# A change to a kernel

A Trainium2 kernel in raw Bass. Each change is traced through the code before it is run; then its result is given, and at the end why.

## The inputs

From the reference program:

~~~python
kernel_name = 'mk_prb_d2_jaxref_r8_587b2d'
~~~

The reference program's inputs, by name, type and shape:

~~~text
L0_attn_query: float32 [4, 1024, 128]
L0_attn_key: float32 [4, 256, 128]
L0_attn_value: float32 [4, 256, 128]
L0_attn_in_proj_weight: float32 [384, 128]
L0_attn_out_proj_weight: float32 [128, 128]
L0_ffn_w_gate: float32 [352, 128]
L0_ffn_w_up: float32 [352, 128]
L0_ffn_w_down: float32 [128, 352]
L1_attn_Wq: float32 [128, 128]
L1_attn_Wk: float32 [128, 128]
L1_attn_Wv: float32 [128, 128]
L1_attn_Wo: float32 [128, 128]
L1_attn_bo: float32 [128]
L1_attn_Wconv: float32 [128, 128, 3]
L1_ffn_gate_w: float32 [128, 8]
L1_ffn_bias: float32 [8]
L1_ffn_up_w: float32 [8, 128, 512]
L1_ffn_up_b: float32 [8, 512]
L1_ffn_down_w: float32 [8, 512, 128]
L1_ffn_down_b: float32 [8, 128]
L1_ffn_sw_up: float32 [128, 512]
L1_ffn_sb_up: float32 [512]
L1_ffn_sw_down: float32 [512, 128]
L1_ffn_sb_down: float32 [128]
~~~

## The kernel

This version passes the check below. Parts that the changes do not touch are left out, as marked.

~~~python
from contextlib import ExitStack
import concourse.bass as bass
from concourse import mybir
ALU = mybir.AluOpType
ACT = mybir.ActivationFunctionType
F32 = mybir.dt.float32
BF16 = mybir.dt.bfloat16
F32R = mybir.dt.float32r
I32 = mybir.dt.int32
U32 = mybir.dt.uint32
AX = mybir.AxisListType
P = 128
B, T, E = 4, 1024, 128
H, D = 16, 8
TILES = B * T // P
CHUNK = 512
CHUNKS = B * T // CHUNK
CT = CHUNK // P
# ... lines 19 to 22 left out
EXPERTS, HID = 8, 512
HT = HID // P
# ... lines 25 to 35 left out
START = 1
# ... lines 37 to 42 left out
COUNTS = {
# ... lines 44 to 47 left out
    "ffn": """
        operand_cleared gate_up_done silu_done hidden_steps magic_done hq_ready hq_turned hqt_copied down_done y_added""",
    "attention": """
        banks_filled banks_read split_steps maxima_stored scores_t_ready
        exp_done unseen_zeroed pv_done v_staged o_copied inverse_done""",
    "between": """
        o_staged o_turned ot_copied projected x_added stats_done moment_steps root_steps xn_ready
        xn_turned xnt_copied rows_kept xnt_saved q_projected q_copied split_steps q_stored logits_done conv_done
        conv_copied k_projected k_copied v_projected v_copied k_stored router_steps sigmoid_done
        conv_split""",
    "plan": """
# ... lines 59 to 65 stand in the diff
SLOT_TILES = (B * T * TOPK - EXPERTS) // CHUNK + EXPERTS
SLOTS = SLOT_TILES * CHUNK
ROW = E + 2
NOWHERE = 1 << 24
HALF = HT * P
BLOCK = 4 * HALF
CUTS = 2 * (EXPERTS + 1)
BATCH_CUTS = CUTS // (B - 1)
BATCH_SENDS = TOPK * TILES // B
SENDS_EACH = BATCH_SENDS // GROUPS
WR, XR, YR = 4, 6, 4
EARLY = 2
# ... lines 78 to 83 left out
def fp4_scales(eng, x, amax, scale, inverse, step, base, scale_free=None):
    eng.tensor_reduce(amax, x, AX.X, ALU.max, apply_absolute_value=True).then_inc(step, 1)
    eng.wait_ge(step, base + 1)
    if scale_free is not None:
        eng.wait_ge(*scale_free)
    eng.tensor_scalar(scale, amax, 1.0 / 6.0, 1e-12, ALU.mult, ALU.max).then_inc(step, 1)
# ... lines 90 to 92 left out
    eng.tensor_scalar(inverse, amax, 1.0 - 2.0 ** -23, None, ALU.mult).then_inc(step, 1)
    eng.wait_ge(step, base + 4)
def fp4_round(eng, x, v, m, inverse, step, base):
    wide = [x.shape[0], x.shape[1], FPB]
    eng.tensor_tensor(v, x, inverse.unsqueeze(2).broadcast_to(wide), ALU.mult).then_inc(step, 1)
# ... lines 98 to 100 left out
    eng.tensor_scalar(m, m, 1.0, MAGIC, ALU.max, ALU.mult).then_inc(step, 1)
    eng.wait_ge(step, base + 3)
    eng.tensor_tensor(v, v, m, ALU.add).then_inc(step, 1)
# ... lines 104 to 107 left out
def moments(dve, stats, mean, var, tmp, step, base):
    n_half = P // 2
    dve.tensor_tensor(mean, stats[:, :, 1], stats[:, :, 4], ALU.add).then_inc(step, 1)
    dve.tensor_tensor(tmp, stats[:, :, 1], stats[:, :, 4], ALU.subtract).then_inc(step, 1)
    dve.tensor_tensor(var, stats[:, :, 2], stats[:, :, 5], ALU.add).then_inc(step, 1)
    dve.wait_ge(step, base + 3)
    dve.tensor_scalar(mean, mean, 0.5, None, ALU.mult).then_inc(step, 1)
    dve.scalar_tensor_tensor(tmp, tmp, 0.25, tmp, ALU.mult, ALU.mult).then_inc(step, 1)
    dve.wait_ge(step, base + 5)
    dve.scalar_tensor_tensor(var, var, 1.0 / (2 * n_half), tmp, ALU.mult, ALU.add).then_inc(step, 1)
def split_parts(pool, x, rest, parts, step, base, passed):
    pool.tensor_scalar(parts[:, 0, :], x, 1.0, 0.0, ALU.mult, ALU.add).then_inc(step, 1)
# ... lines 120 to 122 left out
    pool.tensor_scalar(parts[:, 1, :], rest, 1.0, 0.0, ALU.mult, ALU.add).then_inc(step, 1)
# ... lines 124 to 154 left out
def first_projection(nc, io, sb, dram):
    with ExitStack() as ctx:
        def tmp(name, shape, dt=F32):
            return ctx.enter_context(nc.sbuf_tensor(name, shape, dt))
        def sem(name):
            return ctx.enter_context(nc.semaphore(name))
        def bank(name):
            return ctx.enter_context(nc.psum_tensor(name, [P, 512], F32))
# ... lines 163 to 166 left out
        NB = CHUNK // FPB
        xn = [tmp(f"n_xn{i}", [P, CHUNK]) for i in range(2)]
        xv, xm, xq = (tmp(n, [P, CHUNK]) for n in ("n_v", "n_m", "n_xq"))
        am, sc, inv = (tmp(n, [P, NB]) for n in ("n_am", "n_sc", "n_inv"))
# ... lines 171 to 182 left out
        BT = T // P
        s = sb["counts"]["project"]
        blocks = lambda a: a[:, :].rearrange("p (a b) -> p a b", b=FPB)
        X = sb["x"]
        block = ctx.enter_context(nc.Block())
        @block.sync
        def _(sp):
            x_view = io["x"].rearrange("b (g p) e -> p (b g) e", p=P)
            for b in range(B):
                tiles = slice(b * T // P, (b + 1) * T // P)
                sp.dma_start(X[:, tiles, :], x_view[:, tiles, :]).then_inc(x_in[b], 16)
                if b == 0:
                    sp.dma_start(sb["wqkv"][:, :], io["wqkv"]).then_inc(qkv_in, 16)
# ... lines 196 to 206 left out
        def _(pool):
            def root(b):
                tiles = slice(b * BT, (b + 1) * BT)
                pool.wait_ge(moment_steps, 6 * (b + 1))
                pool.tensor_scalar(var[:, tiles], var[:, tiles], 1.0, EPS, ALU.mult, ALU.add).then_inc(root_steps, 1)
# ... lines 212 to 238 left out
            pool.iota(sb["iota8i"][:, :], [[1, EXPERTS]], base=0, channel_multiplier=0).then_inc(built, 1)
            pool.iota(sb["home"][:, :, :], [[B * T, TOPK], [P, TILES]], base=0, channel_multiplier=1).then_inc(built, 1)
            pool.iota(sb["firsts_i"][:, :], [[CHUNK, SLOT_TILES]], base=0, channel_multiplier=0).then_inc(built, 1)
# ... lines 242 to 252 left out
            pool.memset(sb["empty_row"][:, E:E + 1].bitcast(I32), NOWHERE).then_inc(shaped, 1)
            pool.affine_select(out=sb["earlier"][:, :], in_=sb["earlier"][:, :], compare_op=ALU.is_ge, fill=0.0,
                               base=-1, pattern=[[1, P]], channel_multiplier=-1).then_inc(shaped, 1)
            pool.affine_select(out=sb["upto"][:, :, :], in_=sb["upto"][:, :, :], compare_op=ALU.is_ge, fill=0.0,
                               base=0, pattern=[[1, EXPERTS], [-1, EXPERTS]], channel_multiplier=0).then_inc(shaped, 1)
# ... lines 258 to 261 left out
        def _(dve):
            def statistics(b):
                tiles = slice(b * BT, (b + 1) * BT)
                dve.wait_ge(x_in[b], 16)
                for g in range(b * BT, (b + 1) * BT):
                    dve.bn_stats(stats[:, g, :], X[:, g, :]).then_inc(stats_done, 1)
                dve.wait_ge(stats_done, (b + 1) * BT)
                moments(dve, stats[:, tiles, :], sb["mean"][:, tiles], var[:, tiles], mtmp[:, tiles], moment_steps, 6 * b)
            def normalise(n):
# ... lines 271 to 275 left out
                for t in range(CT):
                    g = n * CT + t
                    dve.tensor_scalar(xn[n % 2][:, t * P:(t + 1) * P], X[:, g, :], sb["mean"][:, g:g + 1],
                                      sb["rstd"][:, g:g + 1], ALU.subtract, ALU.mult).then_inc(s["xn_ready"], 1)
            dve.memset(flat, 0.0).then_inc(w_zero, 1)
            def weights():
# ... lines 282 to 305 left out
        def _(pe):
# ... lines 307 to 320 left out
            def project(n):
# ... lines 322 to 324 left out
                for i, done in enumerate(("q_projected", "k_projected")):
                    pe.matmul(p_qk[n % 2][i][:, :], sb["wqkv"][:, i * E:(i + 1) * E], xnt[:, :],
                              start=True, stop=True, skip_group_check=True).then_inc(s[done], 1)
# ... lines 328 to 334 left out
            def take_off(n, part, copied):
                for i in range(2):
                    pe.wait_ge(s[copied], 2 * n + i + 1)
                    pe.matmul(p_qk[n % 2][i][:, :], sb["minus_identb"][:, :], parts[n % 2][i][:, part, :],
                              start=False, stop=True, skip_group_check=True).then_inc(s["rests_done"], 1)
            def turn_weights():
                pe.wait_ge(w_step, 10)
                pe.wait_ge(s["v_copied"], CHUNKS)
# ... lines 343 to 372 left out
        def _(act):
# ... lines 374 to 412 left out
            act.dma_start(flat[:, 6 * P:6 * P + INNER], io["w_down"]).then_inc(w_in, 16)
# ... lines 414 to 427 left out
def quantised_ffn(nc, sb, dram):
    with ExitStack() as ctx:
        def tmp(name, shape, dt=F32):
            return ctx.enter_context(nc.sbuf_tensor(name, shape, dt))
        def bank(name):
            return ctx.enter_context(nc.psum_tensor(name, [P, 512], F32))
        NB = INNER // FPB
# ... lines 435 to 439 left out
        am, inv = (tmp(n, [P, 2 * NB]) for n in ("f_am", "f_inv"))
# ... lines 441 to 455 left out
        def _(sp):
            store_qk(sp, sb, dram, CHUNKS - 1, 1)
            for par in range(2):
                sp.wait_ge(sb["counts"]["project"][f"q_stored{par}"], STORES * CHUNKS // 2)
                sp.wait_ge(sb["counts"]["project"][f"k_stored{par}"], STORES * CHUNKS // 2)
# ... lines 461 to 477 left out
        def _(pe):
# ... lines 479 to 496 left out
            def down(i):
# ... lines 498 to 508 left out
                last.then_inc(s["down_done"], 1)
# ... lines 510 to 518 left out
        def _(act):
# ... lines 520 to 526 left out
            def copy(i):
                if i >= 2:
                    act.wait_ge(s["down_done"], START + i - 1)
# ... lines 530 to 543 left out
            def add(i):
                act.wait_ge(s["down_done"], START + i + 1)
# ... lines 546 to 560 left out
        def _(dve):
            step = s["hidden_steps"]
            wide = [P, 2 * NB, FPB]
            def scale(i):
                if i:
                    dve.wait_ge(step, scaled(i - 1, QUOTIENT))
                for u in range(2):
                    dve.wait_ge(s["silu_done"], START + 2 * i + u + 1)
                    dve.tensor_tensor(flat(h)[:, u * INNER:(u + 1) * INNER], act_gate[:, u * INNER:(u + 1) * INNER],
                                      p_up[u][:, 0:INNER], ALU.mult).then_inc(step, 1)
# ... lines 571 to 577 left out
                dve.tensor_tensor(v, h[:, :, :], inv[:, :].unsqueeze(2).broadcast_to(wide), ALU.mult).then_inc(step, 1)
                dve.wait_ge(step, scaled(i, QUOTIENT))
                dve.tensor_scalar(m.bitcast(I32), v.bitcast(I32), EXPONENT, None, ALU.bitwise_and).then_inc(step, 1)
            def quantise(i):
                v, m = flat(hv[i % 2]), flat(hm[i % 2])
                dve.wait_ge(s["magic_done"], START + i + 1)
                dve.scalar_tensor_tensor(v, m, MAGIC, v, ALU.add, ALU.add).then_inc(step, 1)
                dve.wait_ge(step, rounded(i, ROUNDED))
                dve.scalar_tensor_tensor(v, v, -MAGIC, m, ALU.add, ALU.subtract).then_inc(step, 1)
# ... lines 587 to 591 left out
class Geometry:
    def __init__(self, layer):
        self.layer = layer
# ... lines 595 to 624 left out
    def order(self):
# ... lines 626 to 640 left out
        turns, outs, emptied, sums_free, before = [], [], [], 0, None
        while sums < units * S or outs:
            n, k, half = pairs // (2 * S), pairs // 2 % S, pairs % 2
            at = n + steps_share[k]
# ... lines 645 to 689 left out
            if what == "pair":
# ... lines 691 to 696 left out
                order.append(("pair", n, k, half))
# ... lines 698 to 700 left out
            if what == "weigh":
                pe = start + weigh_pe[sums % S]
                sums_end[sums] = pe + 2 * PASS_US
                m, st = sums // S, self.steps[sums % S]
                order.append(("weigh", m, sums % S, 0))
                if st["last"]:
                    act = sums_free = copied_end[m, st["c"]] = max(act, sums_end[sums]) + 4 * REDUCE_US
                    order.append(("end", m, st["c"], 0))
                    outs.append((m, st["c"]))
                sums += 1
            before = what
        return order
def counted_before(layer):
    geo = Geometry(0)
    units = B * GROUPS
    ends = T // CHUNK * units
    uses = sum(what in BANK_USES for what, *_ in geo.order())
    layer0 = dict(banks_filled=uses, banks_read=uses, split_steps=units * geo.split, maxima_stored=16 * units, scores_t_ready=2 * units * geo.S,
# ... lines 719 to 724 stand in the diff
    v_all = sb[f"v{layer}"]
    mask_s = [sb["mask_s0"][:, :]] if layer == 0 else [sb["mask_s1"][:, r, :] for r in range(STRIDE)]
    with ExitStack() as ctx:
        def tmp(name, shape, dt=F32):
            return ctx.enter_context(nc.sbuf_tensor(f"a{layer}_{name}", shape, dt))
        def sem(name):
            return ctx.enter_context(nc.semaphore(f"a{layer}_{name}"))
# ... lines 732 to 739 left out
        p_s = [ctx.enter_context(nc.psum_tensor(f"a{layer}_ps{i}", [P, 512], F32)) for i in range(BANKS)]
        p_st = [ctx.enter_context(nc.psum_tensor(f"a{layer}_pst{i}", [P, 2, 512], F32)) for i in range(2)]
        p_o = ctx.enter_context(nc.psum_tensor(f"a{layer}_po", [P, 512], F32))
        s, since = sb["counts"]["attention"], counted_before(layer)
        e = sb["counts"]["experts"]
        if layer == 0:
            raw = [tmp(f"raw{i}", [P, HALF]) for i in range(2)]
# ... lines 747 to 757 left out
        def cut_store(sp, b, i):
            sp.wait_ge(e["cut_done"], START + 2 * (BATCH_CUTS * b + i + 1))
            where = dram["weights"][b * BATCH_CUTS + i, :, :]
            sp.dma_start(where, parts[i % 2][:, :, :].rearrange("p a h -> p (a h)").bitcast(F32)).then_inc(e[f"cut_stored{i % 2}"], 16)
        def cut(pool, b, i):
            at = BATCH_CUTS * b + i
            wait_apart(pool, sb["raw_in"][i % 2], 16 * (BATCH_CUTS // 2 * b + i // 2 + 1), sb["passed"])
            wait_apart(pool, e[f"cut_stored{i % 2}"], START + 16 * (BATCH_CUTS // 2 * b + i // 2), sb["passed"])
            pool.tensor_scalar(parts[i % 2][:, 0, :], raw[i % 2][:, :], 1.0, 0.0, ALU.mult, ALU.add)\
                .then_inc(e["cut_done"], 1)
            pool.wait_ge(e["cut_done"], START + 2 * at + 1)
# ... lines 769 to 771 left out
        def _(sp):
            if layer == 1:
                store_q1(sp, sb, dram, B - 1, 1)
                store_k1(sp, sb, dram, B - 1)
                sp.wait_ge(sb["counts"]["between"]["q_stored"], START + STORES * CHUNKS)
                sp.wait_ge(sb["counts"]["between"]["k_stored"], START + STORES * B)
            use = 0
            for what, n, k, part in order:
                if what == "end" and layer == 0 and n < (B - 1) * GROUPS:
# ... lines 781 to 784 left out
                        if i < BATCH_CUTS and ends != 1:
                            raw_load(sp, b, i)
                if what == "turn_max":
                    sp.wait_ge(s["banks_read"], read(use))
                    sp.dma_start(sb["qp"][n % GROUPS][KROWS:KROWS + PARTS, :, :].rearrange("r j t -> r (j t)"),
                                 top_rows[:, :]).then_inc(s["maxima_stored"], 16)
                if what == "next_load":
# ... lines 792 to 797 stand in the diff
                kt, full = geo.key_tiles, geo.keys // P
                f0 = n % GROUPS * GH * D
                v0 = n // GROUPS * kt
                dst = sb["vh"][n % 2]
                last = pool.tensor_copy(dst[:, 0:full, :, 0:D],
                                        v_all[:, v0:v0 + full, f0:f0 + GH * D]
                                        .rearrange("p k (j d) -> p k j d", d=D))
# ... lines 805 to 811 left out
            def zero_unseen(n, k, half):
# ... lines 813 to 816 left out
                pool.affine_select(out=seen, in_=seen, compare_op=ALU.is_ge, fill=0.0, base=m0,
                                   pattern=[[0, 2], [1, mw]], channel_multiplier=-1 if layer == 0 else -STRIDE)\
                    .then_inc(s["unseen_zeroed"], 1)
            def send_row(at):
                choice, t = at // TILES, at % TILES
                if t == 0:
                    pool.wait_ge(sb["later_in"], 16 * (sb["later_loads"] + 4))
                    if choice:
                        pool.wait_ge(sb["rows_sent"], 16 * TILES * choice)
# ... lines 826 to 845 left out
        def _(pe):
# ... lines 847 to 850 left out
            def fill(n, k, use):
                f, slot = geo.fills[k], n % GROUPS
                if k == 0:
                    pe.wait_ge(sb["loaded"][slot], 16 * LOADS * (layer * B + n // GROUPS + 1))
# ... lines 855 to 878 left out
            def pair(n, k, half):
# ... lines 880 to 892 left out
            def weigh(n, k):
# ... lines 894 to 899 left out
                if st["mask"]:
                    pe.wait_ge(s["unseen_zeroed"], since["unseen_zeroed"] + 2 * (M * n + geo.masked.index(k) + 1))
                for j in range(GH):
                    last = pe.matmul(p_o[VW * j:VW * (j + 1), st["off"]:CHUNK], sb["vh"][n % 2][0:st["rows"], st["kt"], j, :],
                                     probs[local % RING][0:st["rows"], j, st["off"]:CHUNK],
                                     start=st["first"], stop=st["last"], tile_position=(0, VW * j),
                                     skip_group_check=True)
# ... lines 907 to 942 left out
        def _(dve):
# ... lines 944 to 946 left out
            def fill(n, k, use):
# ... lines 948 to 952 left out
                dve.tensor_reduce(out, scores, AX.X, ALU.max).then_inc(s["banks_read"], 1)
            def tail(n, use):
                base = geo.split * n
                top = tops[n % 2]
# ... lines 957 to 965 left out
                dve.scalar_tensor_tensor(top_rest[:, :, :], top[:, :, :], -1.0, top_parts[:, 0, :, :],
                                         ALU.mult, ALU.subtract).then_inc(s["split_steps"], 1)
# ... lines 968 to 1006 left out
def set_rows(pool, sb, choice):
    p = sb["counts"]["plan"]
    pool.tensor_copy(sb["rows"][:, :, E:E + 1].bitcast(I32), sb["home"][:, choice, :].unsqueeze(2)).then_inc(p["rows_set"], 1)
    pool.tensor_copy(sb["rows"][:, :, E + 1:E + 2], sb["gates"][:, :, choice].unsqueeze(2)).then_inc(p["rows_set"], 1)
    pool.wait_ge(p["rows_set"], START + 2 * choice + 2)
def between_layers(nc, sb, dram):
    BT = T // P
    KT = -(-KEYS1 // P)
    with ExitStack() as ctx:
        def tmp(name, shape, dt=F32):
            return ctx.enter_context(nc.sbuf_tensor("b_" + name, shape, dt))
        def bank(name):
            return ctx.enter_context(nc.psum_tensor("b_" + name, [P, 512], F32))
# ... lines 1020 to 1026 left out
        top, where = tmp("top", [P, BT, 8]), tmp("where", [P, BT, 8], U32)
# ... lines 1028 to 1030 left out
        upto, ends, base = tmp("upto", [P, EXPERTS, EXPERTS]), tmp("ends", [P, EXPERTS]), tmp("base", [P, EXPERTS])
# ... lines 1032 to 1034 left out
        p_t, p_y, p_xn, p_q, p_r, p_c, p_k, p_v = (bank(n) for n in "pt py pxn pq pr pc pk pv".split())
# ... lines 1036 to 1038 left out
        X = sb["x"]
# ... lines 1040 to 1051 left out
        def _(pool):
            def root(n):
                wait_apart(pool, s["moment_steps"], START + 6 * (n + 1), sb["passed"])
                pool.tensor_scalar(var[:, :], var[:, :], 1.0, EPS, ALU.mult, ALU.add).then_inc(s["root_steps"], 1)
# ... lines 1056 to 1089 left out
        def _(pe):
            def turn_o(n):
                pe.wait_ge(s["o_staged"], START + n + 1)
                pe.wait_ge(s["ot_copied"], START + n)
                for t in range(CT):
                    last = pe.transpose(p_t[:, t * P:(t + 1) * P], o_st[:, t * P:(t + 1) * P], sb["ident"][:, :])
                last.then_inc(s["o_turned"], 1)
            def project(n):
                pe.wait_ge(s["ot_copied"], START + n + 1)
                pe.wait_ge(s["x_added"], START + n)
# ... lines 1100 to 1102 left out
                last.then_inc(s["projected"], 1)
# ... lines 1104 to 1139 left out
            def rank():
                groups = (TILES + 1) * EXPERTS
                pe.wait_ge(s["router_steps"], START + RS * B)
                pe.wait_ge(s["x_added"], START + CHUNKS)
# ... lines 1144 to 1156 left out
        def _(act):
            def copy_o(n):
                act.wait_ge(s["o_turned"], START + n + 1)
                act.wait_ge(s["projected"], START + n)
                act.activation(o_t[:, :], p_t[:, :], ACT.Copy).then_inc(s["ot_copied"], 1)
# ... lines 1162 to 1197 left out
        def _(dve):
            def stage_o(n):
                dve.wait_ge(s["o_turned"], START + n)
# ... lines 1201 to 1204 left out
                dve.tensor_copy(sb["big"][:, bass.ds(n * CHUNK, CHUNK)],
                                xnt[:, c * CHUNK:(c + 1) * CHUNK]).then_inc(s["xnt_saved"], 1)
            def normalise(n, beside):
                tiles = bass.ds(n * CT, CT)
                dve.wait_ge(s["projected"], START + n + 1)
                dve.tensor_tensor(X[:, tiles, :], X[:, tiles, :], p_y[:, :].rearrange("p (t e) -> p t e", e=E), ALU.add)\
                    .then_inc(s["x_added"], 1)
                wait_apart(dve, s["x_added"], START + n + 1, sb["passed"])
# ... lines 1213 to 1236 left out
            def batch(b):
# ... lines 1238 to 1243 left out
                for t in range(BT):
                    dve.max(top[:, t, :], sig[:, t, :]).then_inc(step, 1)
                wait_apart(dve, step, START + base + 1 + BT, sb["passed"])
                for t in range(BT):
                    dve.max_index(where[:, t, :], top[:, t, :], sig[:, t, :]).then_inc(step, 1)
                at = base + 1 + 2 * BT
                dve.wait_ge(step, START + at)
                dve.tensor_copy(where_f[:, :, :], where[:, :, 0:2]).then_inc(step, 1)
                dve.tensor_tensor(den[:, :], top[:, :, 0], top[:, :, 1], ALU.add).then_inc(step, 1)
                dve.wait_ge(step, START + at + 2)
                wide = [P, BT, EXPERTS]
                iota = sb["iota8"][:, :].unsqueeze(1).broadcast_to(wide)
                tiles = bass.ds(b * BT, BT)
# ... lines 1257 to 1259 left out
                dve.tensor_scalar(den[:, :], den[:, :], 1e-6, None, ALU.add).then_inc(step, 1)
                wait_apart(dve, step, START + at + 5, sb["passed"])
                dve.reciprocal(den[:, :], den[:, :]).then_inc(step, 1)
                dve.tensor_tensor(sb["hot_sum"][:, tiles, :], hot, hot2, ALU.add).then_inc(step, 1)
                dve.wait_ge(step, START + at + 7)
                dve.tensor_tensor(sb["gates"][:, tiles, :], top[:, :, 0:TOPK],
                                  den[:, :].unsqueeze(2).broadcast_to([P, BT, TOPK]), ALU.mult).then_inc(step, 1)
            def place_tokens():
# ... lines 1268 to 1272 left out
                dve.tensor_scalar(counted[:, :], totals, float(CHUNK - 1), None, ALU.add).then_inc(step, 1)
# ... lines 1274 to 1278 left out
                dve.tensor_tensor(upto[:, :, :], sb["upto"][:, :, :],
                                  spread[:, :].unsqueeze(1).broadcast_to([P, EXPERTS, EXPERTS]), ALU.mult).then_inc(step, 1)
                dve.wait_ge(step, START + 4)
                dve.tensor_reduce(ends[:, :], upto[:, :, :], AX.X, ALU.add).then_inc(step, 1)
# ... lines 1283 to 1290 left out
                dve.tensor_reduce(expert_f[:, :], passed_by[:, :, :], AX.X, ALU.add).then_inc(step, 1)
                dve.wait_ge(step, START + 9)
                for i in range(TOPK):
                    dve.tensor_tensor(chosen[:, i, :, :], sb["hot"][:, i, :, :], place[:, :, :], ALU.mult).then_inc(step, 1)
                dve.tensor_scalar(sb["expert_of"][:, :], expert_f[:, :], float(EXPERTS - 1), None, ALU.min).then_inc(step, 1)
                dve.wait_ge(step, START + 12)
                dve.tensor_reduce(slot_f[:, :, :], chosen[:, :, :, :], AX.X, ALU.add).then_inc(step, 1)
                dve.wait_ge(step, START + 13)
                dve.tensor_copy(sb["slots"][:, :, :], slot_f[:, :, :]).then_inc(step, 1)
            dve.memset(sb["hot_sum"][:, TILES:TILES + 1, :], 0.0)
# ... lines 1301 to 1304 left out
def experts(nc, sb, dram, io, out):
    JOBS = CHUNKS + SLOT_TILES
    UPS = JOBS * HT
    BEHIND = 3
    with ExitStack() as ctx:
        def tmp(name, shape, dt=F32):
            return ctx.enter_context(nc.sbuf_tensor("e_" + name, shape, dt))
        def bank(name):
            return ctx.enter_context(nc.psum_tensor("e_" + name, [P, 512], F32))
        UR, RR, HR = 2, 3, 4
        x_parts = [[tmp(f"x{part}{i}", [P, CHUNK], F32R) for part in "ht"] for i in range(2)]
# ... lines 1316 to 1342 stand in the diff
            return j - EARLY if EARLY <= j < EARLY + SLOT_TILES else None
        def shared_chunk(j):
            if slot_tile(j) is not None or j >= JOBS:
                return None
            return j if j < EARLY else j - SLOT_TILES
        def shared_job(n):
            return n if n < EARLY else n + SLOT_TILES
        def weights(j):
            r = slot_tile(j)
            return shared_w if r is None else slot_w[r % WR]
        def biases(j):
            r = slot_tile(j)
            return shared_b if r is None else slot_b[r % WR]
        def run(step):
            for m in range(HT * (JOBS + 1) + 1):
                step(m, m // HT, m % HT)
        @block.sync
        def _(sp):
            def load_weights(r):
                if r >= WR:
                    sp.wait_ge(s["down_done"], START + HT * (EARLY + r - WR + 1))
                    sp.wait_ge(s["sums_read"], START + EARLY + r - WR + 1)
                expert = sp.value_load(sb["expert_of"][0:1, r:r + 1], min_val=0, max_val=EXPERTS - 1)
                sp.dma_start(slot_w[r % WR][:, :, :].rearrange("p (c a) h -> p c (a h)", a=2).bitcast(F32),
                             dram["weights"][bass.ds(2 * expert, 2), :, :].rearrange("c p h -> p c h"))\
                    .then_inc(slot_w_in[r % WR], 16)
                sp.dma_start(slot_b[r % WR][:, :], io["wbias"][bass.ds(expert, 1), :, :].rearrange("c p h -> (c p) h"))\
                    .then_inc(slot_w_in[r % WR], 16)
            def load_rows(r):
                if r >= XR:
                    sp.wait_ge(y_sent[(r - XR) % YR], 16 * CT * ((r - XR) // YR + 1))
# ... lines 1374 to 1385 stand in the diff
                load_rows(r)
            for r in range(1, WR):
                load_weights(r)
            for r in range(SLOT_TILES):
                if r + WR < SLOT_TILES:
                    load_weights(r + WR)
                if XR <= r + XR - 1 < SLOT_TILES:
# ... lines 1393 to 1407 stand in the diff
        def _(pool):
            def add_bias(n):
                xc = X[:, n * CT:(n + 1) * CT, :]
                pool.tensor_tensor(xc, xc, sb["bo"][:, :].unsqueeze(1).broadcast_to([P, CT, E]), ALU.add)\
                    .then_inc(s["bias_added"], 1)
            def send_sums(r):
                pool.wait_ge(s["rows_done"], START + EARLY + r + 1)
                for t in range(CT):
                    pool.indirect_dma_start(dram["chosen"],
                                            bass.IndirectOffsetOnAxis(slot_x[r % XR][:, t, E:E + 1].bitcast(U32), 0),
                                            slot_y[r % YR][:, t, :], None, bounds_check=TOPK * B * T - 1,
                                            oob_is_err=False).then_inc(y_sent[r % YR], 16)
            for n in range(CHUNKS):
# ... lines 1421 to 1435 stand in the diff
                pe.matmul(out_, w_h, m_head, start=start, stop=False, skip_group_check=True)
                pe.matmul(out_, w_t_, m_head, start=False, stop=False, skip_group_check=True)
                return pe.matmul(out_, w_h, m_tail, start=False, stop=stop, skip_group_check=True)
            def up(m, j, h):
                if h == 0:
                    if j == 0:
                        pe.wait_ge(shared_in[0], 2 * 16)
                    r = slot_tile(j)
                    if r is not None:
                        pe.wait_ge(slot_w_in[r % WR], 32 * (r // WR + 1))
                    pe.wait_ge(s["x_tail"], START + j + 1)
                if m >= UR:
                    pe.wait_ge(s["gelu_done"], START + m - UR + 1)
                cols = slice(h * P, (h + 1) * P)
                w = weights(j)
                three_passes(p_up[m % UR][:, :], w[:, 0, cols], w[:, 1, cols], x_parts[j % 2][0][:, :],
                             x_parts[j % 2][1][:, :]).then_inc(s["up_done"], 1)
            def down(m, j, h):
                if m == 0:
                    pe.wait_ge(shared_in[1], 16)
                if h == 0 and j >= 2:
                    pe.wait_ge(s["sums_read"], START + j - 1)
                pe.wait_ge(s["tails_done"], START + m + 1)
                rows = slice(h * P, (h + 1) * P)
                w = weights(j)
                three_passes(p_dn[j % 2][:, :], w[:, 2, rows], w[:, 3, rows], heads[m % HR][:, :], tails[m % HR][:, :],
                             start=h == 0, stop=h == HT - 1).then_inc(s["down_done"], 1)
            def turn_x(j):
                r = slot_tile(j)
                pe.wait_ge(slot_x_in[r % XR], 16 * (r // XR + 1))
                pe.wait_ge(s["x_tail"], START + j)
                for t in range(CT):
                    last = pe.transpose(p_x[:, t * P:(t + 1) * P], slot_x[r % XR][:, t, 0:E], sb["ident"][:, :])
                last.then_inc(s["x_turned"], 1)
            def turn_y(j):
                pe.wait_ge(s["sums_read"], START + j + 1)
                pe.wait_ge(s["rows_done"], START + j)
# ... lines 1473 to 1478 stand in the diff
                    last = pe.transpose(p_t[:, t * P:(t + 1) * P], sb["o"][:, n * CT + t, :], sb["ident"][:, :])
                last.then_inc(s["o_turned"], 1)
            def project(n):
                pe.wait_ge(s["ot_copied"], START + n + 1)
                pe.wait_ge(s["x_added"], START + n)
                for t in range(CT):
                    last = pe.matmul(p_a[:, t * P:(t + 1) * P], o_t[:, t * P:(t + 1) * P], sb["wo1"][:, :],
                                     start=True, stop=True)
                last.then_inc(s["projected"], 1)
            def step(m, j, k):
                if j < JOBS:
                    up(m, j, k)
                if BEHIND <= m < UPS + BEHIND:
# ... lines 1492 to 1504 stand in the diff
                act.wait_ge(s["up_done"], START + m + 1)
                if m >= RR:
                    act.wait_ge(s["tails_done"], START + m - RR + 1)
                act.activation(hidden[m % RR][:, :], p_up[m % UR][:, :], ACT.Gelu, bias=biases(j)[:, k:k + 1])\
                    .then_inc(s["gelu_done"], 1)
                if k % 2 == 0:
                    act.wait_ge(s["gelu_done"], START + m + 1)
                    if m >= HR:
                        act.wait_ge(s["down_done"], START + m - HR + 1)
                    act.activation(heads[m % HR][:, :], hidden[m % RR][:, :], ACT.Copy).then_inc(s["heads_act"], 1)
            def split_x(j):
                act.wait_ge(s["x_turned"], START + slot_tile(j) + 1)
                act.wait_ge(s["up_done"], START + HT * (j - 1))
                act.activation(x_parts[j % 2][0][:, :], p_x[:, :], ACT.Copy).then_inc(s["x_head"], 1)
            def read_sums(j):
                act.wait_ge(s["down_done"], START + HT * (j + 1))
                if j >= 2:
                    act.wait_ge(s["y_turned"], START + j - 1)
                act.activation(sums[j % 2][:, :], p_dn[j % 2][:, :], ACT.Identity, bias=biases(j)[:, HT:HT + 1])\
                    .then_inc(s["sums_read"], 1)
            def keep_rows(j):
                n = shared_chunk(j)
                act.wait_ge(s["y_turned"], START + j + 1)
                if j:
                    act.wait_ge(s["rows_done"], START + j)
                act.activation(acc[:, n * CT:(n + 1) * CT, :], p_y[:, :].rearrange("p (t e) -> p t e", e=E), ACT.Copy)\
                    .then_inc(s["rows_done"], 1)
            def step(m, j, k):
                if k == 3 and 0 < j <= JOBS:
                    read_sums(j - 1)
                if j < JOBS:
                    tile(m, j, k)
                if k == 1 and j < CHUNKS:
# ... lines 1538 to 1544 stand in the diff
            run(step)
        @block.vector
        def _(dve):
            def stage_x(j):
                n = shared_chunk(j)
                whole = sb["big"][:, n * CHUNK:(n + 1) * CHUNK]
                if j >= 2:
                    dve.wait_ge(s["up_done"], START + HT * (j - 1))
                dve.tensor_copy(x_parts[j % 2][0][:, :], whole).then_inc(s["x_head"], 1)
                dve.wait_ge(s["x_head"], START + j + 1)
                dve.tensor_tensor(x_parts[j % 2][1][:, :], whole, x_parts[j % 2][0][:, :].bitcast(F32), ALU.subtract)\
                    .then_inc(s["x_tail"], 1)
            def rest_x(j):
                dve.wait_ge(s["x_head"], START + j + 1)
                dve.tensor_tensor(x_parts[j % 2][1][:, :], p_x[:, :], x_parts[j % 2][0][:, :].bitcast(F32), ALU.subtract)\
                    .then_inc(s["x_tail"], 1)
            def tail(m, j, k):
# ... lines 1562 to 1565 left out
                if m >= HR:
                    dve.wait_ge(s["down_done"], START + m - HR + 1)
# ... lines 1568 to 1572 left out
            def keep_rows(j):
                turned = p_y[:, :].rearrange("p (t e) -> p t e", e=E)
                dve.wait_ge(s["y_turned"], START + j + 1)
                r = slot_tile(j)
                if j:
                    dve.wait_ge(s["rows_done"], START + j)
                if r >= YR:
                    dve.wait_ge(y_sent[r % YR], 16 * CT * (r // YR))
                gate = slot_x[r % XR][:, :, E + 1:E + 2].broadcast_to([P, CT, E])
                dve.tensor_tensor(slot_y[r % YR][:, :, :], turned, gate, ALU.mult).then_inc(s["rows_done"], 1)
            def add_projected(n):
                xc = X[:, n * CT:(n + 1) * CT, :]
# ... lines 1585 to 1607 stand in the diff
                if k == 3 and j < CHUNKS:
                    add_projected(j)
                if k == 1 and shared_chunk(j + 1) is not None:
                    stage_x(j + 1)
                if k == 0 and j >= 2 and slot_tile(j - 2) is not None:
                    keep_rows(j - 2)
# ... lines 1614 to 1624 stand in the diff
        def keep(name, shape, dt=F32):
            sb[name] = ctx.enter_context(nc.sbuf_tensor(name, shape, dt))
        keep("x", [P, TILES, E])
        keep("big", [P, B * T])
        keep("o", [P, TILES, E])
        for name, n in (("wqkv", 3 * E), ("wout", E), ("wq1", E), ("wk1", E), ("wv1", E), ("wo1", E), ("bo", E),
                        ("gw", EXPERTS), ("gbias", EXPERTS), ("wg", INNER), ("wu", INNER), ("minus_half", TILES), ("minus_magic", 1),
                        ("ident", P), ("iota8", EXPERTS)):
            keep(name, [P, n])
        keep("mean", [P, TILES])
        keep("rstd", [P, TILES])
        keep("wconv", [P, STRIDE, E])
        keep("wd", [P, 3, P])
        keep("iota8i", [P, EXPERTS], I32)
        keep("identb", [P, P], BF16)
        keep("minus_identb", [P, P], BF16)
        keep("mask_s0", [P, P], BF16)
        keep("mask_s1", [P, STRIDE, P // STRIDE + 2], BF16)
        keep("rows", [P, TILES, ROW])
        keep("home", [P, TOPK, TILES], I32)
        keep("hot", [P, TOPK, TILES, EXPERTS])
        keep("hot_sum", [P, TILES + 1, EXPERTS], BF16)
        keep("gates", [P, TILES, TOPK])
        keep("slots", [P, TOPK, TILES], U32)
        keep("expert_of", [P, SLOT_TILES], I32)
        keep("firsts", [P, SLOT_TILES])
        keep("firsts_i", [P, SLOT_TILES], I32)
        keep("earlier", [P, P], BF16)
# ... lines 1653 to 1658 stand in the diff
                                        ("out", 2))}
        sb["rows_sent"] = ctx.enter_context(nc.semaphore("rows_sent"))
        sb["counts"] = {stage: {n: ctx.enter_context(nc.semaphore(f"{stage}_{n}")) for n in names.split()}
                        for stage, names in COUNTS.items()}
        sb["loaded"] = [ctx.enter_context(nc.semaphore(f"loaded{g}")) for g in range(GROUPS)]
        sb["passed"] = ctx.enter_context(nc.semaphore("passed"))
        sb["later_in"] = ctx.enter_context(nc.semaphore("later_in"))
        dram = {f"{name}{layer}": nc.dram_tensor(f"{name}{layer}_parts", [2 * GROUPS, rows, D, 2, B * n], BF16,
                                                 kind="Internal").ap()
                for name, rows, layer, n in (("q", PARTS, 0, T), ("k", PARTS, 0, T),
                                             ("q", PARTS, 1, T), ("k", PARTS, 1, KEYS1))}
        dram["weights"] = nc.dram_tensor("weight_parts", [CUTS, P, 2 * HALF], F32, kind="Internal").ap()
        dram["slots"] = nc.dram_tensor("slot_rows", [SLOTS, ROW], F32, kind="Internal").ap()
        dram["chosen"] = nc.dram_tensor("chosen_rows", [TOPK * B * T, E], F32, kind="Internal").ap()
        with ExitStack() as attentions:
            sb["v0"] = sb["rows"]
            sb["v1"] = attentions.enter_context(nc.sbuf_tensor("v1", [P, B * -(-KEYS1 // P), E], F32))
# ... lines 1676 to 1687 left out
def kernel(**inputs):
# ... lines 1689 to 1712 left out
    io = {k: nc.dram_tensor("in_" + k, v.shape, mybir.dt.from_np(v.dtype), kind="ExternalInput").ap()
# ... lines 1714 to 1718 left out
~~~

## The check

Each version is built for the chip and then run in the instruction-level simulator with its race detector on. The run must end, and the outputs must be finite and agree with the reference within bounds. A version can fail by a data race, a semaphore race, a deadlock, NaN or inf, wrong values, a read of memory that it has not written, or a refusal by the build. The simulator fills memory that was never written with NaN and refuses most reads of bytes that still belong to an earlier tile.

## Change 1, to the kernel above

~~~diff
--- before.py
+++ after.py
@@ -59,7 +59,7 @@
         ranked plan_steps rows_set""",
     "experts": """
         cut_done cut_stored0 cut_stored1 x_head x_tail x_turned up_done gelu_done heads_act heads_dve tails_done
-        down_done sums_read y_turned rows_done pairs_added totals_added bias_added o_turned ot_copied projected
+        down_done sums_read y_turned rows_done totals_added bias_added o_turned ot_copied projected
         x_added res_steps res_ready""",
 }
 TOPK = 2
@@ -719,6 +719,14 @@
                   exp_done=2 * units * geo.S, unseen_zeroed=2 * units * len(geo.masked), pv_done=units * geo.S,
                   v_staged=units, o_copied=ends, inverse_done=ends)
     return {name: START + layer * count for name, count in layer0.items()}
+def load_shared(sp, io, sb, dram):
+    for i in range(2):
+        sp.wait_ge(sb["counts"]["experts"][f"cut_stored{i}"], START + 16 * CUTS // 2)
+    shared_in = sb["landed"]["shared"]
+    sp.dma_start(sb["shared_b"][:, :], io["wbias"][EXPERTS, :, :]).then_inc(shared_in[0], 16)
+    for c in range(2):
+        sp.dma_start(sb["shared_w"][:, 2 * c:2 * c + 2, :].rearrange("p a h -> p (a h)").bitcast(F32),
+                     dram["weights"][2 * EXPERTS + c, :, :]).then_inc(shared_in[c], 16)
 def attention(nc, io, sb, dram, layer):
     geo = Geometry(layer)
     F, S, M = geo.F, geo.S, len(geo.masked)
@@ -792,6 +800,8 @@
                     sp.wait_ge(s["scores_t_ready"], since["scores_t_ready"] + 2 * S * (n + 1))
                     load_operands(sp, sb, dram, layer, geo.keys, n // GROUPS + 1, n % GROUPS)
                 use += what in BANK_USES
+            if layer == 1:
+                load_shared(sp, io, sb, dram)
         @block.gpsimd
         def _(pool):
             def stage(n):
@@ -1316,27 +1326,32 @@
         hidden = [tmp(f"hidden{i}", [P, CHUNK]) for i in range(RR)]
         heads = [tmp(f"heads{i}", [P, CHUNK], F32R) for i in range(HR)]
         tails = [tmp(f"tails{i}", [P, CHUNK], F32R) for i in range(HR)]
-        shared_w, shared_b = tmp("shared_w", [P, 4, HALF], F32R), tmp("shared_b", [P, HT + 1])
+        shared_w, shared_b = sb["shared_w"], sb["shared_b"]
         slot_w = [tmp(f"slot_w{i}", [P, 4, HALF], F32R) for i in range(WR)]
         slot_b = [tmp(f"slot_b{i}", [P, HT + 1]) for i in range(WR)]
         slot_x = [tmp(f"slot_x{i}", [P, CT, ROW]) for i in range(XR)]
         slot_y = [tmp(f"slot_y{i}", [P, CT, E]) for i in range(YR)]
         sums = [tmp(f"sums{i}", [P, CHUNK]) for i in range(2)]
-        acc = tmp("acc", [P, TILES, E])
+        acc = tmp("acc", [P, EARLY * CT, E])
         o_t = tmp("o_t", [P, CHUNK])
-        res = [tmp(f"res{i}", [P, CT, P]) for i in range(2)]
-        top, inv = tmp("top", [P, CT]), tmp("inv", [P, CT])
+        top, inv = tmp("top", [P, 2 * CT]), tmp("inv", [P, 2 * CT])
         p_up = [bank(f"pup{i}") for i in range(UR)]
         p_dn = [bank(f"pdn{i}") for i in range(2)]
         p_x, p_t, p_a, p_y = bank("px"), bank("pt"), bank("pa"), bank("py")
+        p_total = [p_t, p_a, p_x, p_y]
         shared_in, slot_w_in, slot_x_in, y_sent, chosen_in, out_stored = (sb["landed"][n] for n in (
             "shared", "slot_w", "slot_x", "sent", "chosen", "out"))
         s = sb["counts"]["experts"]
-        RES = 4
-        FINISH_AT = [HT * (JOBS - 2 + i // 2) + 2 * (i % 2) + 1 for i in range(4)]
-        LATE_FINISHED = len(FINISH_AT)
+        FINAL = [2, 3, 0, 4, 1, 5, 6, 7]
+        RES = 5
+        FINISH_AT = {HT * (JOBS - 1) + 1: 0, HT * JOBS: 1}
+        TURN_AT = {HT * (EARLY + n + SLOT_TILES): EARLY + n for n in range(3)}
+        TURN_AT.update({HT * JOBS: 5, HT * JOBS + 2: 6, HT * (JOBS + 1): 7})
+        ADD_AT = {HT * (JOBS - 2) + 1: 0, HT * (JOBS - 2) + 3: 1, HT * (JOBS - 1) + 1: 2, HT * (JOBS - 1) + 3: 3,
+                  HT * JOBS + 1: 4}
         X = sb["x"]
         picked = [sb["rows"][:, :, 0:E], sb["o"][:, :, :]]
+        res = sb["big"][:, :].rearrange("p (g e) -> p g e", e=E)
         out_view = out.rearrange("b (g p) e -> p (b g) e", p=P)
         block = ctx.enter_context(nc.Block())
         def slot_tile(j):
@@ -1374,12 +1389,6 @@
                 sp.dma_start(slot_x[r % XR][:, :, :],
                              dram["slots"][r * CHUNK:(r + 1) * CHUNK, :].rearrange("(t p) c -> p t c", p=P))\
                     .then_inc(slot_x_in[r % XR], 16)
-            for i in range(2):
-                sp.wait_ge(s[f"cut_stored{i}"], START + 16 * CUTS // 2)
-            sp.dma_start(shared_b[:, :], io["wbias"][EXPERTS, :, :]).then_inc(shared_in[0], 16)
-            for c in range(2):
-                sp.dma_start(shared_w[:, 2 * c:2 * c + 2, :].rearrange("p a h -> p (a h)").bitcast(F32),
-                             dram["weights"][2 * EXPERTS + c, :, :]).then_inc(shared_in[c], 16)
             sp.wait_ge(sb["rows_sent"], 16 * TOPK * TILES)
             load_weights(0)
             for r in range(XR):
@@ -1393,15 +1402,16 @@
                     load_rows(r + XR - 1)
             for i in range(YR):
                 sp.wait_ge(y_sent[i], 16 * CT * len(range(i, SLOT_TILES, YR)))
-            for n in range(CHUNKS):
+            for at, n in enumerate(FINAL):
                 for i in range(TOPK):
                     first = i * B * T + n * CHUNK
                     sp.dma_start(picked[i][:, n * CT:(n + 1) * CT, :],
                                  dram["chosen"][first:first + CHUNK, :].rearrange("(t p) e -> p t e", p=P))\
-                        .then_inc(chosen_in[n // 2], 16)
-            for n in range(CHUNKS):
-                sp.wait_ge(s["res_ready"], START + CT * (n + 1))
-                sp.dma_start(out_view[:, n * CT:(n + 1) * CT, :], res[n % 2][:, :, :]).then_inc(out_stored[n % 2], 16)
+                        .then_inc(chosen_in[at // 2], 16)
+            for at, n in enumerate(FINAL):
+                sp.wait_ge(s["res_ready"], START + CT * (at + 1))
+                tiles = slice(n * CT, (n + 1) * CT)
+                sp.dma_start(out_view[:, tiles, :], res[:, tiles, :]).then_inc(out_stored[at % 2], 16)
             for i in range(2):
                 sp.wait_ge(out_stored[i], 16 * CHUNKS // 2)
         @block.gpsimd
@@ -1421,15 +1431,6 @@
                 add_bias(n)
             for r in range(SLOT_TILES):
                 send_sums(r)
-            for n in range(CHUNKS):
-                pool.wait_ge(chosen_in[n // 2], 2 * 16 * TOPK)
-                tiles = slice(n * CT, (n + 1) * CT)
-                pool.tensor_tensor(picked[0][:, tiles, :], picked[0][:, tiles, :], picked[1][:, tiles, :], ALU.add)\
-                    .then_inc(s["pairs_added"], 1)
-                pool.wait_ge(s["pairs_added"], START + n + 1)
-                pool.wait_ge(s["rows_done"], START + shared_job(n) + 1)
-                pool.tensor_tensor(acc[:, tiles, :], acc[:, tiles, :], picked[0][:, tiles, :], ALU.add)\
-                    .then_inc(s["totals_added"], 1)
         @block.tensor
         def _(pe):
             def three_passes(out_, w_h, w_t_, m_head, m_tail, stop=True, start=True):
@@ -1473,6 +1474,39 @@
                 for t in range(CT):
                     last = pe.transpose(p_y[:, t * P:(t + 1) * P], sums[j % 2][:, t * P:(t + 1) * P], sb["ident"][:, :])
                 last.then_inc(s["y_turned"], 1)
+            def turn_total(n):
+                at, j = FINAL.index(n), shared_job(n)
+                pe.wait_ge(s["sums_read"], START + j + 1)
+                bank_free(at)
+                for t in range(CT):
+                    last = pe.transpose(p_total[at % 4][:, t * P:(t + 1) * P], sums[j % 2][:, t * P:(t + 1) * P],
+                                        sb["ident"][:, :])
+                last.then_inc(s["y_turned"], 1)
+            def bank_free(at):
+                if at == 0:
+                    pe.wait_ge(s["ot_copied"], START + CHUNKS)
+                elif at == 1:
+                    pe.wait_ge(s["x_added"], START + CHUNKS)
+                elif at == 2:
+                    pe.wait_ge(s["x_tail"], START + EARLY + SLOT_TILES)
+                elif at == 3:
+                    pe.wait_ge(s["rows_done"], START + EARLY + SLOT_TILES)
+                else:
+                    pe.wait_ge(s["res_ready"], START + CT * (at - 3))
+            def add_rows(at):
+                n = FINAL[at]
+                tiles = slice(n * CT, (n + 1) * CT)
+                whole = p_total[at % 4][:, :].rearrange("p (t e) -> p t e", e=E)
+                if n < EARLY:
+                    bank_free(at)
+                    pe.wait_ge(s["rows_done"], START + n + 1)
+                    pe.matmul(whole, sb["ident"][:, :], acc[:, tiles, :], start=True, stop=False, skip_group_check=True)
+                if at % 2 == 0:
+                    pe.wait_ge(chosen_in[at // 2], 2 * 16 * TOPK)
+                for i in range(TOPK):
+                    last = pe.matmul(whole, sb["ident"][:, :], picked[i][:, tiles, :], start=False, stop=i == TOPK - 1,
+                                     skip_group_check=True)
+                last.then_inc(s["totals_added"], 1)
             def turn_o(n):
                 pe.wait_ge(s["ot_copied"], START + n)
                 for t in range(CT):
@@ -1492,13 +1526,19 @@
                     down(m - BEHIND, (m - BEHIND) // HT, (m - BEHIND) % HT)
                 if k == 0 and j < CHUNKS:
                     turn_o(j)
-                if k == 0 and j >= 2:
+                if k == 0 and 2 <= j < 2 + EARLY + SLOT_TILES:
                     turn_y(j - 2)
+                if m in TURN_AT:
+                    turn_total(TURN_AT[m])
+                if m in ADD_AT:
+                    add_rows(ADD_AT[m])
                 if k == 0 and slot_tile(j + 1) is not None:
                     turn_x(j + 1)
                 if k == 2 and j < CHUNKS:
                     project(j)
             run(step)
+            for at in range(len(ADD_AT), CHUNKS):
+                add_rows(at)
         @block.scalar
         def _(act):
             def tile(m, j, k):
@@ -1538,7 +1578,7 @@
                     act.wait_ge(s["o_turned"], START + j + 1)
                     act.wait_ge(s["projected"], START + j)
                     act.activation(o_t[:, :], p_t[:, :], ACT.Copy).then_inc(s["ot_copied"], 1)
-                if k == 0 and j >= 2 and shared_chunk(j - 2) is not None:
+                if k == 0 and 2 <= j < 2 + EARLY:
                     keep_rows(j - 2)
                 if k == 0 and slot_tile(j + 1) is not None:
                     split_x(j + 1)
@@ -1585,23 +1625,25 @@
                 dve.wait_ge(s["projected"], START + n + 1)
                 dve.wait_ge(s["bias_added"], START + n + 1)
                 dve.tensor_tensor(xc, xc, p_a[:, :].rearrange("p (t e) -> p t e", e=E), ALU.add).then_inc(s["x_added"], 1)
-            def finish(n):
-                step, base = s["res_steps"], RES * n
-                total = acc[:, n * CT:(n + 1) * CT, :]
-                dve.wait_ge(s["totals_added"], START + n + 1)
-                dve.tensor_reduce(top[:, :], total, AX.X, ALU.max, apply_absolute_value=True).then_inc(step, 1)
-                dve.wait_ge(step, START + base + 1)
+            def finish(pair):
+                step, base = s["res_steps"], RES * pair
+                total = [p_total[at % 4][:, :].rearrange("p (t e) -> p t e", e=E) for at in (2 * pair, 2 * pair + 1)]
+                for i in range(2):
+                    dve.wait_ge(s["totals_added"], START + 2 * pair + i + 1)
+                    dve.tensor_reduce(top[:, i * CT:(i + 1) * CT], total[i], AX.X, ALU.max, apply_absolute_value=True)\
+                        .then_inc(step, 1)
+                dve.wait_ge(step, START + base + 2)
                 dve.tensor_scalar(top[:, :], top[:, :], 0.1, 1e-6, ALU.mult, ALU.add).then_inc(step, 1)
-                dve.wait_ge(step, START + base + 2)
+                dve.wait_ge(step, START + base + 3)
                 dve.reciprocal(inv[:, :], top[:, :]).then_inc(step, 1)
-                dve.wait_ge(step, START + base + 3)
+                dve.wait_ge(step, START + base + 4)
                 dve.tensor_scalar(inv[:, :], inv[:, :], 0.1, None, ALU.mult).then_inc(step, 1)
-                dve.wait_ge(step, START + base + 4)
-                if n >= 2:
-                    dve.wait_ge(out_stored[n % 2], 16 * (n // 2))
-                for t in range(CT):
-                    dve.scalar_tensor_tensor(res[n % 2][:, t, :], acc[:, n * CT + t, :], inv[:, t:t + 1],
-                                             X[:, n * CT + t, :], ALU.mult, ALU.add).then_inc(s["res_ready"], 1)
+                dve.wait_ge(step, START + base + 5)
+                for i in range(2):
+                    n = FINAL[2 * pair + i]
+                    for t in range(CT):
+                        dve.scalar_tensor_tensor(res[:, n * CT + t, :], total[i][:, t, :], inv[:, i * CT + t:i * CT + t + 1],
+                                                 X[:, n * CT + t, :], ALU.mult, ALU.add).then_inc(s["res_ready"], 1)
             def step(m, j, k):
                 if j < JOBS:
                     tail(m, j, k)
@@ -1614,11 +1656,11 @@
                 if k == 0 and slot_tile(j + 1) is not None:
                     rest_x(j + 1)
                 if m in FINISH_AT:
-                    finish(FINISH_AT.index(m))
+                    finish(FINISH_AT[m])
             stage_x(0)
             run(step)
-            for n in range(LATE_FINISHED, CHUNKS):
-                finish(n)
+            for pair in range(len(FINISH_AT), CHUNKS // 2):
+                finish(pair)
 def build(nc, io, out):
     with ExitStack() as ctx:
         sb = {}
@@ -1653,6 +1695,8 @@
         keep("ones", [P, P], BF16)
         keep("upto", [P, EXPERTS, EXPERTS])
         keep("empty_row", [P, ROW])
+        keep("shared_w", [P, 4, HALF], F32R)
+        keep("shared_b", [P, HT + 1])
         sb["raw_in"] = [ctx.enter_context(nc.semaphore(f"raw_in{i}")) for i in range(2)]
         sb["landed"] = {name: [ctx.enter_context(nc.semaphore(f"{name}_landed{i}")) for i in range(n)]
                         for name, n in (("shared", 2), ("slot_w", WR), ("slot_x", XR), ("sent", YR), ("chosen", CHUNKS // 2),
~~~

### Trace

1. The diff, hunk by hunk.
- `COUNTS`: `pairs_added` is dropped from the experts semaphores.
- New `load_shared`: waits on `cut_stored0/1`, then loads `shared_b` and both halves of `shared_w`, incrementing `shared_in[0]` twice and `shared_in[1]` once.
- Attention's sync block calls it at the end of layer 1. The old load in the experts' sync block goes.
- `experts` buffers: `shared_w`, `shared_b` come from `sb`; `acc` shrinks to `EARLY * CT` tiles; `res` becomes a view of `sb["big"]`; `top`, `inv` double. `p_total = [p_t, p_a, p_x, p_y]` is new, with the tables `FINAL`, `TURN_AT`, `ADD_AT`; `FINISH_AT` changes.
- Sync: chosen rows are loaded in `FINAL` order; the stores read `res`.
- GpSimd: the two additions per chunk go.
- PE: new `turn_total`, `bank_free`, `add_rows`; `turn_y` is limited to `j < 2 + EARLY + SLOT_TILES`.
- ACT: `keep_rows` only for jobs 0 and 1.
- DVE: `finish` takes pairs of chunks straight from PSUM.
- `build`: `keep("shared_w")` and `keep("shared_b")`.

2. Constants. `HT = 512 // 128 = 4`, `TILES = 32`, `CHUNKS = 8`, `CT = 4`. `SLOT_TILES = (8192 - 8) // 512 + 8 = 15 + 8 = 23`. `JOBS = 31`, `UPS = 124`, `BEHIND = 3`, `EARLY = 2`. `run` goes m = 0..128. Jobs 0, 1 are shared chunks 0, 1; jobs 2..24 are slot tiles 0..22; jobs 25..30 are shared chunks 2..7, so `shared_job(2) = 25` and `shared_job(7) = 30`.

3. `load_shared`. Are all cuts stored by the end of layer 1's sync stream? `CUTS = 18`, `BATCH_CUTS = 6`, and the raw loads sit under `layer == 0`. Each `cut_stored{i}` receives 9 stores, 144, matching `START + 16 * CUTS // 2`. `up` still waits `shared_in[0], 2 * 16` and `down` waits `shared_in[1], 16`; increments of 32 and 16 meet them exactly. The bytes are written under `sb["shared_w"]` and read under that same buffer. This closes.

4. Space. `shared_w` is 4 * 512 * 4 = 8192 bytes and `shared_b` 20 bytes per partition, now held throughout. The experts stage gives back 12 KiB of `acc` and 4 KiB of `res`, so it shrinks. The attention, between and FFN stages gain 8 KiB each. Their allocations are partly left out, so no total can be formed.

5. Table values.
- `TURN_AT` first part: n = 0 gives key 4 * (2 + 0 + 23) = 100 with value 2; n = 1 gives 104 with value 3; n = 2 gives 108 with value 4.
- The update gives 124 → 5, 126 → 6, 128 → 7.
- `ADD_AT`: 117 → 0, 119 → 1, 121 → 2, 123 → 3, 125 → 4.
- `FINISH_AT`: 121 → 0, 124 → 1.

6. Is a chunk's sum ready at its turn step? For the late keys: chunk 7 is job 30, whose last down is index 123, issued at m = 126 by `down(m - BEHIND, ...)`; the turn is at m = 128. Chunk 6, job 29, has last down 119, issued at m = 122; its turn is at 126. Chunk 5, job 28, has last down 115, issued at m = 118; its turn is at 124. These three come after their producers.

7. The early keys. Chunk 2 is job 25; its ups are m = 100..103 and its downs carry indices 100..103, issued at m = 103..106. Its turn stands at m = 100. The old path, `turn_y(j - 2)` at `k == 0`, turned job 25 at j = 27, m = 108. The new key equals `HT * shared_job(n)`, two jobs earlier.

8. PE at m = 100, in program order: `up(100, 25, 0)`, then `down(97, 24, 1)`, then `turn_y(23)` (k = 0, 2 <= 25 < 27), then `turn_total(2)`. The last begins with `pe.wait_ge(s["sums_read"], START + j + 1)`, which is START + 26.

9. Who raises `sums_read` to START + 26? The only printed increment is in `read_sums` on ACT, one per job in job order, so the 26th is `read_sums(25)`. That first does `act.wait_ge(s["down_done"], START + HT * (j + 1))`, START + 104. `down_done` gets one increment per `down`. At m = 100 PE has issued indices 0..97, which is 98 increments. Even `read_sums(24)` needs START + 100.

10. Could the remaining downs pass the blocked wait? Indices 98..103 stand later in PE's own stream, at m = 101..106. The Trainium skill gives each engine one instruction stream, and the TensorE reorder window only pulls weight loads ahead while matmuls stay in program order. Those downs therefore never run before the wait is met. PE waits for `sums_read` 26, ACT waits for `down_done` from PE: a cycle on every schedule.

11. Does START or another source lift the count? START is 1 on both sides, and the waits compare START plus a job count. `sums_read` appears with `.then_inc` nowhere else in the printed experts code, and the left-out DVE lines belong to `tail`, which follows gelu results. The keys 104 and 108 repeat the fault: chunk 3 is job 26, last down 107 issued at m = 110; chunk 4 is job 27, last down 111 issued at m = 114.

12. Remaining places, briefly. `bank_free(0)` waits `ot_copied` START + 8, reached long before m = 100; `bank_free(1)` waits `x_added` START + 8, likewise early. `bank_free(2)` asks `x_tail` START + 25, which covers the last `rest_x` for job 24; `p_x` is then unread.

13. `bank_free(3)` asks `rows_done` START + 25, job 24's `keep_rows`, at DVE step 104. It would guard `p_y` before chunk 4's transposes overwrite it.

14. `res` over `big`: the last `stage_x(30)` is at DVE m = 117 and the first `finish` at m = 121; `finish` waits `totals_added`, which PE raises after `up` waited `x_tail` for the same chunks, and `res_ready` guards the stores. The chunks staged in `big` have been consumed.

15. The removed GpSimd waits on `chosen_in` and `rows_done` reappear in `add_rows`: 2 * 16 * 2 = 64 per pair on `chosen_in[at // 2]`, and `rows_done` START + n + 1 for chunks 0 and 1. `finish` reads one PSUM tensor per DVE instruction, with `X` from SBUF, which is allowed.

16. Weighing. The cycle at m = 100 comes from fixed integers and does not depend on timing. A refusal for space in an earlier stage cannot be shown from the printed lines. No race is met before job 25. The forecast is a deadlock: PE in `turn_total(2)` and ACT in `read_sums` wait for each other.

Verdict before the run: it deadlocks (chance of passing: 3 in 100).

### Result

The version deadlocked.

~~~text
DeadlockException: Deadlock detected!
simulate(): machine quiescent with 5 timeline(s) still parked — deadlock:
  Core 0: PE waits for ACT, ACT waits for PE.
  The program has branches, so an instruction said to be still to come may never run.
  Core 0: PE is stuck at I-18102 (EventSemaphore, just before kernel.py:1482): experts_sums_read (Sem207) is 25 and must be >= 27. ACT I-19008 (Activation, kernel.py:1563) would add 1, but comes 7 instructions after I-18998, where ACT is stuck; 6 more instructions would add to it.
  Core 0: ACT is stuck at I-18998 (EventSemaphore, just before kernel.py:1548): experts_up_done (Sem201) is 102 and must be >= 103. PE I-18110 (Matmult, kernel.py:1439) would add 1, but comes 7 instructions after I-18102, where PE is stuck; 22 more instructions would add to it.
  Core 0: SP is stuck at I-16517 (EventSemaphore, just before kernel.py:1408): sent_landed2 (Sem116) is 320 and must be >= 384. PL I-16851 (DMACopy, kernel.py:1426) would add 16, but comes 1 instruction after I-16850, where PL is stuck; 3 more instructions would add to it.
  Core 0: DVE is stuck at I-19686 (EventSemaphore, just before kernel.py:1609): experts_gelu_done (Sem202) is 102 and must be >= 103. ACT I-18999 (Activation, kernel.py:1548) would add 1, but comes 1 instruction after I-18998, where ACT is stuck; 22 more instructions would add to it.
  Core 0: PL is stuck at I-16850 (RegisterMove, just before kernel.py:1426): experts_rows_done (Sem209) is 25 and must be >= 26. DVE I-19708 (TensorTensor, kernel.py:1622) would add 1, but comes 13 instructions after I-19686, where DVE is stuck.
~~~

## Trying a fix

Step 9 has the fault: PE, at `experts_sums_read` 25, needs 27 (START + 26). ACT, however, is parked earlier than `read_sums`, in `tile(101, 25, 1)`, on `experts_up_done` 102 of 103. The first `TURN_AT` keys, step 11's two included, need two more jobs, as `turn_y` had.

~~~diff
--- before.py
+++ after.py
@@ -1346,5 +1346,5 @@
         RES = 5
         FINISH_AT = {HT * (JOBS - 1) + 1: 0, HT * JOBS: 1}
-        TURN_AT = {HT * (EARLY + n + SLOT_TILES): EARLY + n for n in range(3)}
+        TURN_AT = {HT * (EARLY + n + SLOT_TILES + 2): EARLY + n for n in range(3)}
         TURN_AT.update({HT * JOBS: 5, HT * JOBS + 2: 6, HT * (JOBS + 1): 7})
         ADD_AT = {HT * (JOBS - 2) + 1: 0, HT * (JOBS - 2) + 3: 1, HT * (JOBS - 1) + 1: 2, HT * (JOBS - 1) + 3: 3,
~~~

Keys become 108, 112 and 116. `read_sums` of jobs 25, 26 and 27 stands at 107, 111 and 115, after their last downs at 106, 110 and 114; the additions start at 117. Counts do not change. The risk is a hidden value fault: `add_rows` accumulates with `start=False` onto four transposes in one bank. If each transpose clears the bank's written-bits, three quarters of those sums are overwritten. A pass remains likelier. Chance of passing: 70 in 100.

The patched version gave wrong values.

~~~text
output 0 (4, 1024, 128): relative error 1.497e-01 (under 2e-2 is asked for); farthest at (2, 289, 17): -1.4700766801834106 for -2.688323497772217
~~~

### A second try, on top of the first

The deadlock is gone, so its cause was right, and the fault it hid now shows as wrong values. Row 289 of batch 2 is token 2337, in chunk 4, tile `t` = 2 of its bank. `turn_total(4)` fills bank `p_y` with four `pe.transpose` calls. By the Trainium skill's page on PSUM, a matmul with its start flag clears the written-bits of its whole bank; if each transpose starts so, only tile 3 keeps its bits. `add_rows`, with `start=False`, then overwrites tiles 0 to 2 and drops the shared expert's sum. The result is likely this, since the transpose's own flag is not printed. The change's accumulation onto these transposes set it off. A repair can clear once per bank: identity matmuls, with `start` only at `t` = 0, keep the PSUM total as designed.

~~~diff
--- before.py
+++ after.py
@@ -1480,6 +1480,6 @@
                 bank_free(at)
                 for t in range(CT):
-                    last = pe.transpose(p_total[at % 4][:, t * P:(t + 1) * P], sums[j % 2][:, t * P:(t + 1) * P],
-                                        sb["ident"][:, :])
+                    last = pe.matmul(p_total[at % 4][:, t * P:(t + 1) * P], sums[j % 2][:, t * P:(t + 1) * P],
+                                     sb["ident"][:, :], start=t == 0, stop=False, skip_group_check=True)
                 last.then_inc(s["y_turned"], 1)
             def bank_free(at):
~~~

With `sums` stationary and `ident` moving, each matmul yields the block's transpose. The first clears the bank, the next three overwrite cleared columns and set their bits, and both additions in `add_rows` accumulate everywhere. Chunks 0 and 1 already use one whole-bank start. Waits, increments and space stay as they were. The remaining risk is another value fault behind this one, or the flag reading being wrong; the failing tile fits it well. Chance of passing: 88 in 100.

The patched version passed the check.

The run confirms that both faults are gone together; the matmul hunk was never run without the new keys, and the patched version was not run on a chip. It adds no wait. It gives up the transpose mode: each sum now passes as fp32 products with the identity, checked only within the bounds. The accumulation in PSUM stays. `turn_y` needs no mending: its bank is `p_total[3]` too, but nothing accumulates onto what `turn_y` writes there.

## Why change 1 failed

Rule for the deadlock, from the code and the first message: a wait must not depend on instructions later in its own stream. Before the change, `turn_y(j - 2)` turned each job two jobs after its own first step, which kept the wait behind its producers. The Trainium skill's hang page names unsatisfiable semaphore waits as a cause of hangs, so a chip would hang too (not run).

Rule for the wrong values, from the page on PSUM named above: a start clears the written-bits of the whole bank, in the 32-partition quadrants it writes (here all four), not only of the columns written, and a later matmul without a start overwrites wherever the bit is clear. So after several starts there, only the columns written from the last start on can be added to. That each transpose starts is inferred from the runs, not printed. Before the change it did no harm: the turned sums were read out to SBUF, and GpSimd did the additions there, with nothing accumulating in PSUM. On a chip the second fault would give wrong numbers and no error.

The trace in hindsight. The forecast was right about the deadlock. Steps 8 and 9 decided it, with the part of step 10 on PE's own order: PE's wait at m = 100, the 98 downs issued by then, and the missing downs behind the wait.

Step 10, "ACT waits for `down_done` from PE", is false. ACT is stuck earlier, in `tile` at m = 101, on `up_done`. Step 16, "ACT in `read_sums`", repeats this; `read_sums(24)` comes only at m = 103. The `down_done` shortage is a second obstacle that ACT never reached.

The run shows that the build accepted the kernel, which settles the open space doubt of step 4. The repeats for keys 104 and 108 in step 11 follow from the code but were never reached in the failing run; the patched version moves both chunks, to 112 and 116.

The trace missed the second fault. Steps 12 and 13 ask when each bank is free, and step 15 which engine reads it, but no step follows the written-bits from the four transposes of `turn_total` to the `start=False` matmuls of `add_rows`. The deadlock hid this until the keys were mended.

To carry over. When a schedule table moves a consumer onto an engine's step loop, compute for each entry the step at which that same engine issues the last producer, and the step at which the engine between reads it. Then find where each other engine first stalls, since that may come before the wait that looks like the partner. When a change starts to accumulate onto a PSUM bank filled in pieces, also follow the starts in that bank: in the quadrants that a piece covers, none may come between the write of the piece and the last addition onto it.
